# A change to a kernel

A Trainium2 kernel in raw Bass. Each change is traced through the code before it is run; then its result is given, and at the end why.

## The inputs

From the reference program:

~~~python
kernel_name = 'mk_decoder_postln_d2_seqx_r4_0848f8'
~~~

The reference program's inputs, by name, type and shape:

~~~text
x: float32 [4, 512, 256]
ctx_1024: float32 [4, 512, 256]
mask_BxSxS2_ik0: int32 [4, 512, 512]
L0_attn_W_qkv: float32 [256, 3072]
L0_attn_W_out: float32 [1024, 256]
L0_attn_b_out: float32 [256]
L0_xattn_Wq: float32 [256, 256]
L0_xattn_bq: float32 [256]
L0_xattn_Wk: float32 [256, 256]
L0_xattn_bk: float32 [256]
L0_xattn_Wv: float32 [256, 256]
L0_xattn_bv: float32 [256]
L0_xattn_rel_pos_emb: float32 [255, 16]
L0_ffn_gate_w: float32 [8, 256]
L0_ffn_w1: float32 [8, 1024, 256]
L0_ffn_w2: float32 [8, 256, 1024]
L0_ffn_w3: float32 [8, 1024, 256]
L1_attn_norm_w: float32 [4, 256]
L1_attn_W_in: float32 [4, 1024, 256]
L1_attn_conv_w: float32 [4, 512, 4]
L1_attn_conv_b: float32 [4, 512]
L1_attn_W_x: float32 [4, 96, 512]
L1_attn_W_dt: float32 [4, 512, 64]
L1_attn_b_dt: float32 [4, 512]
L1_attn_A_log: float32 [4, 512, 16]
L1_attn_D: float32 [4, 512]
L1_attn_W_out: float32 [4, 256, 512]
L1_xattn_qkv_w: float32 [768, 256]
L1_xattn_qkv_b: float32 [768]
L1_xattn_sa_out_w: float32 [256, 256]
L1_xattn_sa_out_b: float32 [256]
L1_xattn_in_proj_w: float32 [768, 256]
L1_xattn_in_proj_b: float32 [768]
L1_xattn_mha_out_w: float32 [256, 256]
L1_xattn_mha_out_b: float32 [256]
L1_xattn_lin1_w: float32 [1024, 256]
L1_xattn_lin1_b: float32 [1024]
L1_xattn_lin2_w: float32 [256, 1024]
L1_xattn_lin2_b: float32 [256]
L1_xattn_ln1_g: float32 [256]
L1_xattn_ln1_b: float32 [256]
L1_xattn_ln2_g: float32 [256]
L1_xattn_ln2_b: float32 [256]
L1_xattn_ln3_g: float32 [256]
L1_xattn_ln3_b: float32 [256]
L1_ffn_w_gate: float32 [1024, 256]
L1_ffn_w_up: float32 [1024, 256]
L1_ffn_w_down: float32 [256, 1024]
~~~

## The kernel

This version passes the check below. Parts that the changes do not touch are left out, as marked.

~~~python
import math
from contextlib import ExitStack
import concourse.bass as bass
from concourse import mybir
F32 = mybir.dt.float32
BF16 = mybir.dt.bfloat16
I32 = mybir.dt.int32
ALU = mybir.AluOpType
ACT = mybir.ActivationFunctionType
AX = mybir.AxisListType
P = 128
EXPERT = 6144
NT_MOE = 39
# ... lines 14 to 40 stand in the diff
         "z0", "z1", "z2", "z3", "t0", "t1", "xi0", "xi1", "xi2", "xi3")
# ... lines 42 to 50 left out
(R_ABO, R_BBV, R_SAB, R_L1G, R_L1B, R_INBV, R_MHAB, R_L2G, R_L2B, R_LIN2B, R_L3G, R_L3B) = range(12)
C_VB, C_QB, C_KB, C_L1B, C_BQ, C_BK, C_POS, C_N = 0, 2, 4, 6, 14, 18, 22, 26
M_CW, M_CB, M_DTB, M_D, M_NW, M_A, M_N = 0, 16, 20, 24, 28, 30, 94
ARENA = 47116
ROUND = 1.5 * 2.0 ** 23
LN64 = math.log(64.0)
def decoder(nc, d, out):
    B, S, D = d["x"].shape
    T = S // P
    KC = D // P
    NL = 4
    DI = 512
    NS = 16
    F = 1024
    FC = F // P
    NE = 8
    CI = DI // P
    with ExitStack() as ctx:
        def sb(name, shape, dt=F32):
            return ctx.enter_context(nc.sbuf_tensor(name, shape, dt))
        def sem(name):
            return ctx.enter_context(nc.semaphore(name))
        PS = ctx.enter_context(nc.psum_tensor("PS", [P, 8, 512], F32))
        ident = sb("ident", [P, P])
        ones = sb("ones", [P, P])
        sel = sb("sel", [P, NS], BF16)
        epsc = sb("epsc", [P, 1])
        pri = sb("pri", [P, NE])
        cols = sb("cols", [P, C_N])
        mcol = sb("mcol", [P, NL, M_N])
        gateW = sb("gateW", [P, KC, NE])
        wgu = sb("wgu", [P, KC, 2 * F], BF16)
        wdn = sb("wdn", [P, FC, D], BF16)
        wred = sb("wred", [P, 4])
        wmean = sb("wmean", [P, 4])
# ... lines 86 to 100 left out
        qs_e = sb("qs_e", [P, 2])
        qb_b = sb("qb_b", [P, 2, 4])
        qb_e = sb("qb_e", [P, 2, KC])
# ... lines 104 to 136 left out
        l_e = sb("l_e", [P, NT_MOE])
# ... lines 138 to 144 stand in the diff
                self.at = at
            def __call__(self, shape, dt=F32):
                words = 1
                for n in shape[1:]:
                    words *= n
                if dt == BF16:
                    words //= 2
                v = AR[0:shape[0], self.at:self.at + words]
                if dt != F32:
                    v = v.bitcast(dt)
                self.at += words
                assert self.at <= ARENA, self.at
                if len(shape) == 3:
                    v = v.rearrange("p (a b) -> p a b", a=shape[1])
                if len(shape) == 4:
                    v = v.rearrange("p (a b c) -> p a b c", a=shape[1], b=shape[2])
                if len(shape) == 5:
                    v = v.rearrange("p (a b c e) -> p a b c e", a=shape[1], b=shape[2], c=shape[3])
                return v
        def wv(at, kc, n):
            return AR[:, at:at + kc * n].rearrange("p (c n) -> p c n", c=kc)
        ar = Arena(33552)
        X = ar([P, T, D])
        XT = ar([P, KC, S])
# ... lines 169 to 176 stand in the diff
        a_qT = ar([P, 8, 512])
        b_kT_at = ar.at
# ... lines 179 to 183 left out
        ar = Arena(b_kT_at)
# ... lines 185 to 187 left out
        ar = Arena(40720)
        a_V = ar([P, T, F])
        b_V = ar([P, T, 512])
        ar = Arena(40720)
        b_S = ar([P, 2, 2, 512])
        b_oT = ar([P, 4, 512])
        ar = Arena(5120)
        w_raw = ar([P, EXPERT])
        ar = Arena(12288)
        xw = [ar([P, EXPERT]) for k in range(3)]
        ar = Arena(40720)
# ... lines 199 to 203 left out
        ar = Arena(34316)
        c_b = [ar([P, 3, T, D]) for b in range(B)]
        mWin, mWx, mWdt, dgc = wv(0, KC, 2 * DI), wv(2048, CI, P), AR[0:64, 2560:3072], wv(3072, 16, P)
        ar = Arena(5120)
# ... lines 208 to 219 left out
        R_all = ar([P, B, T, D])
# ... lines 221 to 224 left out
        assert ar.at == 34316
# ... lines 226 to 228 left out
        m_cb = ar([P, 4, 512])
# ... lines 230 to 256 stand in the diff
        ld_a = sem("ld_a")
        ld_b = sem("ld_b")
        ld_raw = sem("ld_raw")
        ld_ex = [sem(f"ld_ex{k}") for k in range(3)]
# ... lines 261 to 268 stand in the diff
                                            sem("lists"), sem("places"))
# ... lines 270 to 272 left out
        ld_e = sem("ld_e")
# ... lines 274 to 276 left out
        const_set = sem("const_set")
# ... lines 278 to 284 stand in the diff
        dve_own_x = sem("dve_own_x")
        act_own_x = sem("act_own_x")
        pj_ps, pj_ev = sem("pj_ps"), sem("pj_ev")
        tm_ps, tm_ev = sem("tm_ps"), sem("tm_ev")
        tr_ps, tr_a, tr_v = sem("tr_ps"), sem("tr_a"), sem("tr_v")
        ln_mv, ln_std, ln_out = sem("ln_mv"), sem("ln_std"), sem("ln_out")
# ... lines 291 to 303 left out
                                                             sem("d_hc"), sem("d_y"), sem("d_dd"), sem("d_yz"))
# ... lines 305 to 311 stand in the diff
# ... lines 312 to 314 left out
        wqkv = wv(W_QKV, KC, 3 * F)
        waout = wv(W_AOUT, FC, D)
        wbq, wbk, wbv = wv(W_BQ, KC, 512), wv(W_BK, KC, 512), wv(W_BV, KC, D)
        winp = wv(W_INP, KC, 3 * D)
        wval, wsa, wmha = wv(W_VAL, KC, D), wv(W_SA, KC, D), wv(W_MHA, KC, D)
        wlin1, wlin2 = wv(W_LIN1, KC, F), wv(W_LIN2, FC, D)
# ... lines 321 to 325 left out
        class Own:
            def __init__(self, eng, s, base, per):
                self.eng, self.s, self.base, self.per, self.n = eng, s, base * per, per, 0
            def mark(self, ins):
                self.n += 1
                ins.then_inc(self.s, 1)
                return self.n
            def wait(self, n=None):
                self.eng.wait_ge(self.s, self.base + (self.n if n is None else n))
            def link(self, ins):
                self.mark(ins)
                self.wait()
            def close(self):
                assert self.n == self.per, (self.s.name, self.n, self.per)
        @block.sync
        def _(sp):
# ... lines 342 to 410 left out
            def c_spread(j, n):
                if 4 * j + n // 4 > 0:
                    sp.wait_ge(d_hc, 2 * (N_STATE * j + n - 3))
                sp.dma_start(m_cb[:, n % 4, :], d["cs"][j % 2][n:n + 1, :].to_broadcast([P, 512])).then_inc(ld_c[n % 4], 16)
            def e_loads():
                sp.dma_start(winp, kmaj(d["winp"])).then_inc(ld_e, 16)
                sp.dma_start(wval, kmaj(d["wval"])).then_inc(ld_e, 16)
                sp.dma_start(wsa, kmaj(d["wsa"])).then_inc(ld_e, 16)
# ... lines 419 to 424 stand in the diff
                for n in range(N_STATE):
# ... lines 426 to 429 left out
                    if n == 1 and i == N_ITEM - 1:
# ... lines 431 to 436 stand in the diff
                        sp.wait_ge(sh_ps, turn(i, "dt3") + 1)
                        weights(l + 1, "x")
                    if n == 13 and b == 0 and l > 0:
# ... lines 440 to 461 stand in the diff
            pool.memset(sel[:], 0.0).then_inc(const_set, 1)
            pool.memset(ones[:], 1.0).then_inc(const_set, 1)
            pool.memset(epsc[:], 1e-5).then_inc(const_set, 1)
            pool.memset(nround[:], -ROUND).then_inc(const_set, 1)
            pool.memset(upper[:], 1.0).then_inc(const_set, 1)
            pool.memset(R, 0.0).then_inc(const_set, 1)
# ... lines 468 to 498 left out
            def scale(b, at, n, probs):
                s0 = AT(b, at)
                for i in range(n):
                    pool.wait_ge(den_ok, s0 + i + 1)
                    pool.tensor_tensor(probs[:, i % 4], probs[:, i % 4],
                                       rden[:, i % 4, :].rearrange("p (q o) -> p q o", o=1).to_broadcast([P, 2, 512]),
                                       ALU.mult).then_inc(scaled, 1)
# ... lines 506 to 598 left out
            for i in range(N_ITEM):
                for w in range(N_STEP):
# ... lines 601 to 608 stand in the diff
            act.activation(mcol[:, :, M_A:M_N], mcol[:, :, M_A:M_N], ACT.Exp).then_inc(act_set, 1)
            act.wait_ge(pads, 5)
            act.activation(ln_0[:], ln_0[:], ACT.Exp, scale=-1.0).then_inc(ln0_ok, 1)
            act.wait_ge(ln0_ok, 1)
            act.activation(ln_0[:], ln_0[:], ACT.Ln, bias=1.0).then_inc(ln0_ok, 1)
            act.wait_ge(ln0_ok, 2)
            act.activation(n_ln0[:], ln_0[:], ACT.Copy, scale=-(1.0 + 2.0 ** -21)).then_inc(ln0_ok, 1)
            def tr_ev(u, dst, base):
                act.wait_ge(tr_ps, TR(base, u) + 1)
                act.activation(dst, PS[:, 6, :].rearrange("p (t q) -> p t q", q=P)
# ... lines 619 to 629 stand in the diff
                act.wait_ge(ln_mv, LN(b, i) + 1)
                act.activation(std[:], mv[:, :, 1], ACT.Sqrt, bias=epsc[:, 0:1]).then_inc(ln_std, 1)
            def attend(b, at, n, src, zero_key, probs, pT):
                s0, g0 = AT(b, at), GT(b, at // 4)
                for i in range(n + LAG):
                    if i < n:
# ... lines 636 to 640 left out
                        for q in range(2):
                            ins = act.activation(probs[:, i % 4, q, :], src(i, q), ACT.Exp,
                                                 bias=nm[:, i % 4, q:q + 1], accum_out=sm[:, i % 4, q:q + 1])
# ... lines 644 to 837 left out
            for i in range(N_ITEM):
                for w in range(N_STEP):
# ... lines 840 to 844 left out
                    if w == 8:
# ... lines 846 to 884 stand in the diff
            pe.wait_ge(dve_set, 1)
            def tr(b, u, src, c0=0, ln=None):
                if u:
                    pe.wait_ge(tr_a, TR(b, u))
                    pe.wait_ge(tr_v, TR(b, u))
                for t in range(T):
                    if ln is not None:
                        pe.wait_ge(ln_out, LN(b, ln) * T + t + 1)
                    for c in range(KC):
# ... lines 894 to 910 stand in the diff
                s0, g0, o0 = AT(b, at), GT(b, at // 4), OT(b, ot)
# ... lines 912 to 977 left out
            def attention(b):
# ... lines 979 to 985 left out
                for t in range(T):
                    tm(b, TM_AO + t, a_oT, t, waout, kc=FC)
                for t in range(T):
                    tm(b, TM_BV + t, CT, t, wbv)
                tr(b, TR_LNA, X, ln=0)
                pe.wait_ge(tr_a, TR.one(b, TR_LNB))
# ... lines 992 to 999 stand in the diff
                        ins = pe.transpose(PS[:, t, m * P:(m + 1) * P], b_oT[:, m, t * P:(t + 1) * P], ident[:])
                    ins.then_inc(bo_ps, 1)
                tr(b, TR_LNB, X, ln=1)
                pe.wait_ge(tr_a, TR.one(b, TR_CB))
                pe.wait_ge(tr_v, TR.one(b, TR_CB))
# ... lines 1005 to 1159 left out
                add_up(W)
# ... lines 1161 to 1233 stand in the diff
            for g in range(4):
# ... lines 1235 to 1238 left out
            v.tensor_tensor(cols[:, C_BQ:C_BQ + 4], cols[:, C_BQ:C_BQ + 4], cols[:, C_POS:C_POS + 4], ALU.add).then_inc(r_init, 1)
# ... lines 1240 to 1251 left out
            def settle():
                v.sem_inc(passed, 1)
            def bc(row, t=T):
                return rep[:, row:row + 1, :].to_broadcast([P, t, D])
            def tr_ev(b, u, dst):
                v.wait_ge(tr_ps, TR(b, u) + 1)
# ... lines 1258 to 1264 stand in the diff
                own.link(ins)
                settle()
                for t in range(T):
                    ins = v.bn_aggr(mv[:, t, :], bst[:, t, :])
                ins.then_inc(ln_mv, 1)
# ... lines 1270 to 1556 left out
            for hf in range(2):
# ... lines 1558 to 1637 stand in the diff
    from concourse.bass_utils import run_bass_kernel_spmd as run
# ... lines 1639 to 1651 left out
    rep = np.stack([g["L0_attn_b_out"], g["L0_xattn_bv"], g[L1 + "sa_out_b"], g[L1 + "ln1_g"], g[L1 + "ln1_b"],
# ... lines 1653 to 1655 left out
    cols = np.concatenate([pcol(g[L1 + "qkv_b"][512:768]), pcol(inb[0:256]), pcol(inb[256:512]), pcol(g[L1 + "lin1_b"]),
                           pcol(strips(g["L0_xattn_bq"], 1)), pcol(strips(g["L0_xattn_bk"], 1)), pcol(strips(pos, 1))], 1)
# ... lines 1658 to 1689 left out
~~~

## The check

Each version is built for the chip and then run in the instruction-level simulator with its race detector on. The run must end, and the outputs must be finite and agree with the reference within bounds. A version can fail by a data race, a semaphore race, a deadlock, NaN or inf, wrong values, a read of memory that it has not written, or a refusal by the build. The simulator fills memory that was never written with NaN and refuses most reads of bytes that still belong to an earlier tile.

## Change 1, to the kernel above

~~~diff
--- before.py
+++ after.py
@@ -14,27 +14,39 @@
 CAP = 2048
 W_QKV, W_AOUT, W_BQ, W_BK, W_BV = 0, 6144, 8192, 9216, 10240
 W_INP, W_VAL, W_SA, W_MHA, W_LIN1, W_LIN2 = 0, 1536, 2048, 2560, 3072, 5120
-PJ_A, PJ_BK, PJ_BQ, PJ_EV, PJ_EK, PJ_EQ, PJ_L1, PJ_N = 0, 16, 20, 24, 26, 28, 30, 38
-TM_AV, TM_AO, TM_BV, TM_SA, TM_EV, TM_MHA, TM_L2, TM_N = 0, 8, 12, 16, 20, 24, 28, 32
+PJ_A, PJ_BK, PJ_BQ, PJ_EK, PJ_EV, PJ_EQ, PJ_L1, PJ_N = 0, 16, 20, 24, 26, 28, 30, 38
+TM_AV, TM_AO, TM_BV, TM_EV, TM_SA, TM_MHA, TM_L2, TM_N = 0, 8, 12, 16, 20, 24, 28, 32
 TR_X, TR_C, TR_LNA, TR_LNB, TR_CB, TR_LND, TR_E1, TR_E2, TR_N = 0, 1, 2, 3, 4, 5, 6, 7, 8
 LN_D, LN_N = 2, 9
 AT_A, AT_B, AT_E, AT_N = 0, 32, 64, 80
 OT_A, OT_B, OT_E, OT_N = 0, 8, 12, 14
 LAG = 3
+F_LAG = 2
+Q_WIDE = 2
+class Two:
+    def __init__(self, r, p):
+        self.r, self.p, self.b = r, p, 2 * r + p
 class Count:
-    def __init__(self, n, p, batches=4):
+    def __init__(self, n, p, starts=None, batches=4):
         self.n, self.p, self.first = n, p, batches * p
+        self.starts = tuple(starts or (p,)) + (n,)
     def one(self, b, u):
         return b * self.p + u
     def two(self, b, u):
-        return b * (self.n - self.p) + (self.first + u - self.p)
+        k = max(i for i, at in enumerate(self.starts[:-1]) if at <= u)
+        at, end = self.starts[k:k + 2]
+        return self.first + b.r * 2 * (self.n - self.p) + 2 * (at - self.p) + b.p * (end - at) + (u - at)
     def __call__(self, b, u):
         return self.one(b, u) if u < self.p else self.two(b, u)
-PJ, TM, TR = Count(PJ_N, PJ_EV), Count(TM_N, TM_SA), Count(TR_N, TR_CB)
+PJ = Count(PJ_N, PJ_EK, (PJ_EK, PJ_EV, PJ_EQ, PJ_L1))
+TM = Count(TM_N, TM_EV, (TM_EV, TM_SA, TM_MHA, TM_L2))
+TR = Count(TR_N, TR_CB, (TR_CB, TR_LND, TR_E1, TR_E2))
 AT, GT, OT = Count(AT_N, AT_E), Count(AT_N // 4, AT_E // 4), Count(OT_N, OT_E)
 class LnCount:
     def __call__(self, b, i):
-        return b * 2 + i if i < 2 else b + 8 if i == 2 else b * 6 + (9 + i)
+        return b * 2 + i if i < 2 else b + 8 if i == 2 else 12 + b.r * 12 + (i - 3) * 2 + b.p
+def place(count, b, u, m):
+    return count(b, u) % m if isinstance(b, Two) else u % m
 LN = LnCount()
 N_LAYER, N_BATCH, N_ITEM, N_STATE, N_STEP = 4, 4, 16, 16, 32
 TURNS = ("cv0", "cv1", "cv2", "cv3", "o0", "o1", "xp", "o2", "dt0", "dt1", "dt2", "dt3", "o3",
@@ -138,7 +150,11 @@
         l_r = sb("l_r", [P, NT_MOE])
         e_list = sb("e_list", [P, NT_MOE], I32)
         r_list = sb("r_list", [P, NT_MOE], I32)
-        fq = sb("fq", [P, T, 8])
+        fq = [sb(f"fq{p}", [P, T, 8]) for p in range(2)]
+        bst_e = [sb(f"bst_e{p}", [P, T, 6]) for p in range(2)]
+        mv_e = [sb(f"mv_e{p}", [P, T, 2]) for p in range(2)]
+        std_e = [sb(f"std_e{p}", [P, T]) for p in range(2)]
+        rstd_e = [sb(f"rstd_e{p}", [P, T]) for p in range(2)]
         AR = sb("AR", [P, ARENA])
         class Arena:
             def __init__(self, at):
@@ -169,8 +185,6 @@
         CT = ar([P, KC, S])
         R = ar([P, T, D])
         rep = ar([P, 12, D])
-        c_x = ar([P, T, D])
-        ctx_b = ar([P, T, D])
         ar = Arena(10752)
         probs = ar([P, 4, 2, 512])
         pT = [ar([P, 2, 4, 512]) for k in range(2)]
@@ -230,27 +244,39 @@
         dgd = ar([P, CI, P])
         m_u = [m_u0, wv(13324 + 512, 2, 512)]
         ar = Arena(7168)
-        e_probs = ar([P, 4, 2, 512])
+        rep_e = ar([P, 12, D])
         e_pT0 = ar([P, 2, 4, 512])
         assert ar.at <= 15884
-        ar = Arena(7168)
-        s_f1 = ar([P, FC, 512])
-        assert ar.at <= 15884
+        ar = Arena(10240)
+        first_x, first_c = [], []
+        for p in range(2):
+            first_x.append(ar([P, T, D]))
+            first_c.append(ar([P, T, D]))
         ar = Arena(19980)
-        s_vT = ar([P, KC, 512])
-        s_qT = ar([P, 2 * KC, 512])
-        s_kT = ar([P, KC, 512])
-        s_V = ar([P, T, D])
-        s_oT = ar([P, KC, 512])
+        s_vT = [ar([P, KC, 512]) for p in range(2)]
+        s_qT = [ar([P, Q_WIDE * KC, 512]) for p in range(2)]
+        s_kT = [ar([P, KC, 512]) for p in range(2)]
+        s_V = [ar([P, T, D]) for p in range(2)]
+        at_probs = ar.at
+        e_probs = ar([P, 4, 2, 512])
         e_pT = [e_pT0, ar([P, 2, 4, 512])]
-        assert ar.at <= 33552
-        ar = Arena(7168)
-        f_q = ar([P, T, D])
-        f_xT = ar([P, KC, 512], BF16)
+        e_X = [ar([P, T, D]) for p in range(2)]
+        at_xt = ar.at
+        e_XT = [ar([P, KC, S]) for p in range(2)]
+        e_CT = [ar([P, KC, S]) for p in range(2)]
+        e_R = [ar([P, T, D]) for p in range(2)]
+        s_oT = s_vT
+        ar = Arena(at_probs)
+        s_f1 = [ar([P, FC, 512]) for p in range(2)]
+        ar = Arena(at_xt)
+        f_h = ar([P, 4, F])
+        ar = Arena(19980)
+        f_q = [ar([P, T, D]) for p in range(2)]
+        f_xT = [ar([P, KC, 512], BF16) for p in range(2)]
         f_sg = ar([P, 2, 512])
-        f_h = ar([P, T, F])
-        f_hT = ar([P, FC, 512], BF16)
-        assert ar.at <= 15884
+        f_hT = ar([P, 4, FC, P], BF16)
+        c_x = lambda b: first_x[b.p] if b.r == 0 else e_R[b.p]
+        ctx_b = lambda b: first_c[b.p] if b.r == 0 else s_kT[b.p].rearrange("p c n -> p (c n)").rearrange("p (t n) -> p t n", t=T)
         ld_const = sem("ld_const")
         ld_x = sem("ld_x")
         ld_msk = sem("ld_msk")
@@ -261,8 +287,8 @@
         ld_tok = [sem(f"ld_tok{k}") for k in range(3)]
         st_y = [sem(f"st_y{k}") for k in range(3)]
         st_x1, zeroed, scattered = sem("st_x1"), sem("zeroed"), sem("scattered")
-        ld_x1, ld_cb, gathered = sem("ld_x1"), sem("ld_cb"), [sem(f"gathered{k}") for k in range(4)]
-        st_x2, ld_x2, ld_rep = sem("st_x2"), sem("ld_x2"), sem("ld_rep")
+        ld_x1, ld_cb, gathered = sem("ld_x1"), [sem(f"ld_cb{p}") for p in range(2)], [sem(f"gathered{k}") for k in range(4)]
+        st_x2, ld_x2, ld_rep = sem("st_x2"), [sem(f"ld_x2{p}") for p in range(2)], sem("ld_rep")
         st_c, ld_c = sem("st_c"), [sem(f"ld_c{k}") for k in range(4)]
         ld_wdt = sem("ld_wdt")
         top_ok, rank_ps, slot_ok, lists, places = (sem("top_ok"), sem("rank_ps"), sem("slot_ok"),
@@ -278,7 +304,7 @@
         act_set = sem("act_set")
         dve_set = sem("dve_set")
         wmean_ps = sem("wmean_ps")
-        st_out = sem("st_out")
+        st_out = [sem(f"st_out{p}") for p in range(2)]
         dve_own = sem("dve_own")
         dve_own_m = sem("dve_own_m")
         dve_own_e = sem("dve_own_e")
@@ -305,7 +331,7 @@
         f_gu, f_sgd, f_hd = sem("f_gu"), sem("f_sgd"), sem("f_hd")
         f_ht, f_hta, f_o, f_acc = sem("f_ht"), sem("f_hta"), sem("f_o"), sem("f_acc")
         passed = sem("passed")
-        f_tr, f_trv, f_hq = sem("f_tr"), sem("f_trv"), sem("f_hq")
+        f_tr, f_trv, f_xv, f_hq = sem("f_tr"), sem("f_trv"), sem("f_xv"), sem("f_hq")
         block = ctx.enter_context(nc.Block())
         ORDER = (1, 2, 3, 0)
         def head(j, q, per):
@@ -419,6 +445,9 @@
                 sp.dma_start(wmha, kmaj(d["wmha"])).then_inc(ld_e, 16)
                 sp.dma_start(wlin1, kmaj(d["wlin1"])).then_inc(ld_e, 16)
                 sp.dma_start(wlin2, kmaj(d["wlin2"])).then_inc(ld_e, 16)
+            def pair_loads(b):
+                sp.dma_start(c_x(b), d["x2"][b.b].rearrange("(t p) n -> p t n", p=P)).then_inc(ld_x2[b.p], 16)
+                sp.dma_start(ctx_b(b), d["ctx"][b.b].rearrange("(t p) n -> p t n", p=P)).then_inc(ld_cb[b.p], 16)
             c_out(0)
             for i in range(N_ITEM):
                 l, b = i // B, i % B
@@ -431,6 +460,9 @@
                         sp.wait_ge(d_delta, 2 * N_ITEM)
                         sp.wait_ge(sh_ps, turn(i - 1, "z3") + 1)
                         e_loads()
+                        sp.dma_start(rep_e, d["rep"].rearrange("(o r) n -> o r n", o=1).to_broadcast([P, 12, D])).then_inc(ld_rep, 16)
+                        sp.wait_ge(st_x2, 16 * B)
+                        pair_loads(Two(0, 0))
                     if n == 11 and i + 1 < N_ITEM:
                         c_out(i + 1)
                     if n == 12 and (i + 1) % B == B - 1 and l + 1 < NL:
@@ -440,22 +472,18 @@
                         sp.wait_ge(sh_ps, turn(i, "o3") + 1)
                         weights(l, "out")
             sp.wait_ge(sh_ev, turn(N_ITEM, "o3") + 1)
-            sp.dma_start(c_x, d["x2"][0:1].rearrange("o (t p) n -> p (o t) n", p=P)).then_inc(ld_x2, 16)
-            sp.dma_start(ctx_b, d["ctx"][0:1].rearrange("o (t p) n -> p (o t) n", p=P)).then_inc(ld_cb, 16)
-            sp.dma_start(rep, d["rep"].rearrange("(o r) n -> o r n", o=1).to_broadcast([P, 12, D])).then_inc(ld_rep, 16)
-            def next_loads(b):
-                sp.wait_ge(tr_ps, TR.two(b, TR_LND) + 1)
-                sp.sem_inc(passed, 1)
-                sp.dma_start(c_x, d["x2"][bass.ds(b + 1, 1)].rearrange("o (t p) n -> p (o t) n", p=P)).then_inc(ld_x2, 16)
-                sp.dma_start(ctx_b, d["ctx"][bass.ds(b + 1, 1)].rearrange("o (t p) n -> p (o t) n", p=P)).then_inc(ld_cb, 16)
+            pair_loads(Two(0, 1))
             def store(b):
                 sp.wait_ge(ln_out, LN(b, LN_N - 1) * T + T)
-                sp.dma_start(out[bass.ds(b, 1)].rearrange("o (t p) n -> p (o t) n", p=P), X).then_inc(st_out, 16)
-            with sp.Fori(0, B - 1) as b:
-                next_loads(b)
-                store(b)
-            store(B - 1)
-            sp.wait_ge(st_out, B * 16)
+                sp.dma_start(out[b.b].rearrange("(t p) n -> p t n", p=P), e_X[b.p]).then_inc(st_out[b.p], 16)
+            for p in range(2):
+                sp.wait_ge(ln_mv, LN(Two(0, p), 7) + 1)
+                pair_loads(Two(1, p))
+            for r in range(B // 2):
+                for p in range(2):
+                    store(Two(r, p))
+            for p in range(2):
+                sp.wait_ge(st_out[p], B // 2 * 16)
         @block.gpsimd
         def _(pool):
             pool.memset(ident[:], 0.0).then_inc(const_set, 1)
@@ -601,8 +629,9 @@
                     weighted(N_STEP * i + w)
                     if i + 1 < N_ITEM:
                         start_of(i, w)
-            with pool.Fori(0, B) as b:
-                scale(b, AT_E, 16, e_probs)
+            for r in range(B // 2):
+                for p in range(2):
+                    scale(Two(r, p), AT_E, 16, e_probs)
         @block.scalar
         def _(act):
             act.wait_ge(ld_const, 64)
@@ -619,11 +648,11 @@
                                if len(dst.shape) == 3 else PS[:, 6, :], ACT.Copy).then_inc(tr_a, 1)
             def pj(b, u, dst, func=ACT.Copy, scale=1.0, bias=0.0):
                 act.wait_ge(pj_ps, PJ(b, u) + 1)
-                act.activation(dst, PS[:, u % 4, :], func, bias=bias, scale=scale).then_inc(pj_ev, 1)
+                act.activation(dst, PS[:, place(PJ, b, u, 4), :], func, bias=bias, scale=scale).then_inc(pj_ev, 1)
             def pj_q(b, u, qT, c, nc, scale, bias):
                 act.wait_ge(pj_ps, PJ(b, u) + 1)
                 for k in range(2):
-                    ins = act.activation(qT[:, k * nc + c, :], PS[:, u % 4, :], ACT.Identity,
+                    ins = act.activation(qT[:, k * nc + c, :], PS[:, place(PJ, b, u, 4), :], ACT.Identity,
                                          bias=bias[:, k, c:c + 1], scale=scale[:, k:k + 1])
                 ins.then_inc(pj_ev, 1)
             def ln(b, i):
@@ -846,39 +875,65 @@
                         silus(i)
                     if i + 2 < N_ITEM:
                         opening(i, w)
-            with act.Fori(0, B) as b:
-                tr_ev(TR_CB, CT[:, 0, :], b)
-                ln(b, 3)
-                tr_ev(TR_LND, XT[:, 0, :], b)
-                for c in range(KC):
-                    pj(b, PJ_EV + c, s_vT[:, c, :], ACT.Identity, bias=cols[:, C_VB + c:C_VB + c + 1])
-                for c in range(KC):
-                    pj(b, PJ_EK + c, s_kT[:, c, :], ACT.Identity, bias=cols[:, C_KB + c:C_KB + c + 1])
-                ln(b, 4)
-                tr_ev(TR_E1, XT[:, 0, :], b)
-                for c in range(KC):
-                    pj_q(b, PJ_EQ + c, s_qT, c, KC, qs_e, qb_e)
-                attend(b, AT_E, 16, lambda i, q: PS[:, 2 * (i % 2) + q, :], False, e_probs, e_pT)
-                ln(b, 5)
-                tr_ev(TR_E2, XT[:, 0, :], b)
-                for c in range(FC):
-                    pj(b, PJ_L1 + c, s_f1[:, c, :], ACT.Relu, bias=cols[:, C_L1B + c:C_L1B + c + 1])
-                ln(b, 6)
-                ln(b, 7)
-                for t in range(T + 1):
-                    for i in range(2 * t, 2 * t + 2) if t < T else ():
-                        act.wait_ge(f_gu, b * 8 + i + 1)
-                        if i >= 2:
-                            act.wait_ge(f_hd, b * 8 + i - 1)
-                        act.activation(f_sg[:, i % 2, :], PS[:, 2 * (i % 2), :], ACT.Silu,
-                                       scale=fq[:, t, 2:3]).then_inc(f_sgd, 1)
-                    if t:
-                        act.wait_ge(f_ht, b * T + t)
+            def ln_e(b, i):
+                act.wait_ge(ln_mv, LN(b, i) + 1)
+                act.activation(std_e[b.p][:], mv_e[b.p][:, :, 1], ACT.Sqrt, bias=epsc[:, 0:1]).then_inc(ln_std, 1)
+            def bit_ffn(pair):
+                k0 = pair[0].r * 8
+                for k in range(8 + F_LAG):
+                    if k < 8:
+                        t, b = k // 2, pair[k % 2]
+                        for i in range(2):
+                            n = (k0 + k) * 2 + i
+                            act.wait_ge(f_gu, n + 1)
+                            if n >= 2:
+                                act.wait_ge(f_hd, n - 1)
+                            act.activation(f_sg[:, i, :], PS[:, 2 * i, :], ACT.Silu, scale=fq[b.p][:, t, 2:3]).then_inc(f_sgd, 1)
+                    if k >= F_LAG:
+                        n = k0 + k - F_LAG
+                        act.wait_ge(f_ht, n + 1)
+                        if n >= 4:
+                            act.wait_ge(f_o, n - 3)
                         for g in range(2):
-                            ins = act.activation(f_hT[:, 4 * g:4 * g + 4, (t - 1) * P:t * P],
+                            ins = act.activation(f_hT[:, n % 4, 4 * g:4 * g + 4, :],
                                                  PS[:, 4 + g, :].rearrange("p (c q) -> p c q", q=P), ACT.Copy)
                         ins.then_inc(f_hta, 1)
-                ln(b, 8)
+            for r in range(B // 2):
+                pair = (Two(r, 0), Two(r, 1))
+                for b in pair:
+                    tr_ev(TR_CB, e_CT[b.p][:, 0, :], b)
+                for b in pair:
+                    for c in range(KC):
+                        pj(b, PJ_EK + c, s_kT[b.p][:, c, :], ACT.Identity, bias=cols[:, C_KB + c:C_KB + c + 1])
+                for b in pair:
+                    ln_e(b, 3)
+                for b in pair:
+                    tr_ev(TR_LND, e_XT[b.p][:, 0, :], b)
+                for b in pair:
+                    for c in range(KC):
+                        pj(b, PJ_EV + c, s_vT[b.p][:, c, :], ACT.Identity, bias=cols[:, C_VB + c:C_VB + c + 1])
+                for b in pair:
+                    ln_e(b, 4)
+                for b in pair:
+                    tr_ev(TR_E1, e_XT[b.p][:, 0, :], b)
+                for b in pair:
+                    for c in range(KC):
+                        pj_q(b, PJ_EQ + c, s_qT[b.p], c, KC, qs_e, qb_e)
+                for b in pair:
+                    attend(b, AT_E, 16, lambda i, q: PS[:, 2 * (i % 2) + q, :], False, e_probs, e_pT)
+                for b in pair:
+                    ln_e(b, 5)
+                for b in pair:
+                    tr_ev(TR_E2, e_XT[b.p][:, 0, :], b)
+                for b in pair:
+                    for c in range(FC):
+                        pj(b, PJ_L1 + c, s_f1[b.p][:, c, :], ACT.Relu, bias=cols[:, C_L1B + c:C_L1B + c + 1])
+                for i in (6, 7):
+                    for b in pair:
+                        ln_e(b, i)
+                bit_ffn(pair)
+                for b in pair:
+                    ln_e(b, 8)
         @block.tensor
         def _(pe):
             pe.wait_ge(const_set, 22)
@@ -894,17 +949,17 @@
                         ins = pe.transpose(PS[:, 6 + c, t * P:(t + 1) * P], src[:, t, (c0 + c) * P:(c0 + c + 1) * P], ident[:])
                 ins.then_inc(tr_ps, 1)
             def pj(b, u, w, xT, c, kc=KC, p0=0):
-                if u - p0 >= 4:
+                if u - p0 >= 4 or isinstance(b, Two):
                     pe.wait_ge(pj_ev, PJ(b, u) - 3)
                 for k in range(kc):
-                    ins = pe.matmul(PS[:, u % 4, :], w[:, k, c * P:(c + 1) * P], xT[:, k, :],
+                    ins = pe.matmul(PS[:, place(PJ, b, u, 4), :], w[:, k, c * P:(c + 1) * P], xT[:, k, :],
                                     start=k == 0, stop=k == kc - 1)
                 ins.then_inc(pj_ps, 1)
             def tm(b, u, xT, t, w, kc=KC, n0=0, n=D):
                 if u >= 2:
                     pe.wait_ge(tm_ev, TM(b, u) - 1)
                 for k in range(kc):
-                    ins = pe.matmul(PS[:, 4 + u % 2, 0:n], xT[:, k, t * P:(t + 1) * P], w[:, k, n0:n0 + n],
+                    ins = pe.matmul(PS[:, 4 + place(TM, b, u, 2), 0:n], xT[:, k, t * P:(t + 1) * P], w[:, k, n0:n0 + n],
                                     start=k == 0, stop=k == kc - 1)
                 ins.then_inc(tm_ps, 1)
             def attend(b, at, n, qT, kT, V, per, ot, probs, pT, between=None):
@@ -992,8 +1047,8 @@
                 pe.wait_ge(tr_v, TR.one(b, TR_LNB))
                 for c in range(4):
                     pj(b, PJ_BQ + c, wbq, XT, c)
-                pe.wait_ge(pj_ev, PJ.one(b, PJ_EV))
-                pe.wait_ge(tm_ev, TM.one(b, TM_SA))
+                pe.wait_ge(pj_ev, PJ.one(b, PJ_EK))
+                pe.wait_ge(tm_ev, TM.one(b, TM_EV))
                 attend(b, AT_B, 32, b_qT, b_kT, b_V, 4, OT_B, probs, pT)
                 for t in range(T):
                     for m in range(4):
@@ -1161,73 +1216,96 @@
             for w in O_SLOT:
                 end_of(N_ITEM, w)
             pe.wait_ge(sh_ev, turn(N_ITEM, "o3") + 1)
-            with pe.Fori(0, B) as b:
-                pe.wait_ge(ld_cb, (b + 1) * 16)
-                pe.wait_ge(f_acc, b * T)
-                pe.sem_inc(passed, 1)
-                tr(b, TR_CB, ctx_b)
-                pe.wait_ge(tr_a, TR.two(b, TR_LND))
-                pe.wait_ge(tr_v, TR.two(b, TR_LND))
-                tr(b, TR_LND, X, ln=3)
-                pe.wait_ge(tr_a, TR.two(b, TR_E1))
-                pe.wait_ge(tr_v, TR.two(b, TR_E1))
-                pe.wait_ge(ld_e, 96)
-                for c in range(KC):
-                    pj(b, PJ_EV + c, wval, XT, c, p0=PJ_EV)
-                pe.wait_ge(pj_ev, PJ.two(b, PJ_EK))
-                for t in range(T):
-                    tm(b, TM_SA + t, s_vT, t, wsa)
-                for c in range(KC):
-                    pj(b, PJ_EK + c, winp[:, :, D:2 * D], CT, c, p0=PJ_EV)
-                for t in range(T):
-                    tm(b, TM_EV + t, CT, t, winp, n0=2 * D)
-                tr(b, TR_E1, R, ln=4)
-                pe.wait_ge(tr_a, TR.two(b, TR_E2))
-                pe.wait_ge(tr_v, TR.two(b, TR_E2))
-                for c in range(KC):
-                    pj(b, PJ_EQ + c, winp, XT, c)
-                pe.wait_ge(pj_ev, PJ.two(b, PJ_L1))
-                pe.wait_ge(tm_ev, TM.two(b, TM_MHA))
-                attend(b, AT_E, 16, s_qT, s_kT, s_V, 4, OT_E, e_probs, e_pT)
-                for t in range(T):
-                    tm(b, TM_MHA + t, s_oT, t, wmha)
-                tr(b, TR_E2, R, ln=5)
-                pe.wait_ge(tr_a, TR.two(b, TR_N))
-                pe.wait_ge(tr_v, TR.two(b, TR_N))
-                for c in range(FC):
-                    pj(b, PJ_L1 + c, wlin1, XT, c)
-                pe.wait_ge(pj_ev, PJ.two(b, PJ_N))
-                for t in range(T):
-                    tm(b, TM_L2 + t, s_f1, t, wlin2, kc=FC)
-                pe.wait_ge(f_tr, (b * 2 + 1) * 1)
-                for c in range(KC):
-                    for t in range(T):
-                        ins = pe.transpose(PS[:, 6 + c, t * P:(t + 1) * P], f_q[:, t, c * P:(c + 1) * P], ident[:])
-                ins.then_inc(f_trv, 1)
-                pe.wait_ge(f_tr, (b * 2 + 2) * 1)
-                for t in range(T + 1):
-                    for i in range(2 * t, 2 * t + 2) if t < T else ():
-                        if i >= 2:
-                            pe.wait_ge(f_hd, b * 8 + i - 1)
-                        for g in range(2):
-                            for k in range(KC):
-                                ins = pe.matmul(PS[:, 2 * (i % 2) + g, :], f_xT[:, k, t * P:(t + 1) * P],
-                                                wgu[:, k, g * F + i % 2 * 512:g * F + (i % 2 + 1) * 512],
-                                                start=k == 0, stop=k == KC - 1)
-                        ins.then_inc(f_gu, 1)
-                    if t:
-                        pe.wait_ge(f_hq, b * T + t)
+            def tr_free(b, u):
+                pe.wait_ge(tr_a, TR(b, u) + 1)
+                pe.wait_ge(tr_v, TR(b, u) + 1)
+            def bit_ffn(pair):
+                k0 = pair[0].r * 8
+                for b in pair:
+                    pe.wait_ge(f_tr, b.b + 1)
+                    if b.b:
+                        pe.wait_ge(f_xv, b.b)
+                    for c in range(KC):
+                        for t in range(T):
+                            ins = pe.transpose(PS[:, 6 + c, t * P:(t + 1) * P], f_q[b.p][:, t, c * P:(c + 1) * P], ident[:])
+                    ins.then_inc(f_trv, 1)
+                pe.wait_ge(f_xv, pair[1].b + 1)
+                for k in range(8 + F_LAG):
+                    if k < 8:
+                        t, b = k // 2, pair[k % 2]
+                        for i in range(2):
+                            n = (k0 + k) * 2 + i
+                            if n >= 2:
+                                pe.wait_ge(f_hd, n - 1)
+                            for g in range(2):
+                                for kc in range(KC):
+                                    ins = pe.matmul(PS[:, 2 * i + g, :], f_xT[b.p][:, kc, t * P:(t + 1) * P],
+                                                    wgu[:, kc, g * F + i * 512:g * F + (i + 1) * 512],
+                                                    start=kc == 0, stop=kc == KC - 1)
+                            ins.then_inc(f_gu, 1)
+                    if k >= F_LAG:
+                        n = k0 + k - F_LAG
+                        pe.wait_ge(f_hq, n + 1)
                         for c in range(FC):
                             ins = pe.transpose(PS[:, 4 + c // 4, (c % 4) * P:(c % 4 + 1) * P],
-                                               f_h[:, t - 1, c * P:(c + 1) * P], ident[:])
+                                               f_h[:, n % 4, c * P:(c + 1) * P], ident[:])
                         ins.then_inc(f_ht, 1)
-                        pe.wait_ge(f_hta, b * T + t)
-                        if t > 2:
-                            pe.wait_ge(f_acc, b * T + t - 2)
+                        pe.wait_ge(f_hta, n + 1)
+                        if k - F_LAG >= 2:
+                            pe.wait_ge(f_acc, n - 1)
                         for c in range(FC):
-                            ins = pe.matmul(PS[:, 6 + (t - 1) % 2, 0:D], f_hT[:, c, (t - 1) * P:t * P], wdn[:, c, :],
+                            ins = pe.matmul(PS[:, 6 + n % 2, 0:D], f_hT[:, n % 4, c, :], wdn[:, c, :],
                                             start=c == 0, stop=c == FC - 1)
                         ins.then_inc(f_o, 1)
+            pe.wait_ge(ld_e, 96)
+            for r in range(B // 2):
+                pair = (Two(r, 0), Two(r, 1))
+                if r:
+                    pe.wait_ge(f_acc, r * 8)
+                for b in pair:
+                    pe.wait_ge(ld_cb[b.p], (r + 1) * 16)
+                    tr(b, TR_CB, ctx_b(b))
+                for b in pair:
+                    tr_free(b, TR_CB)
+                    for c in range(KC):
+                        pj(b, PJ_EK + c, winp[:, :, D:2 * D], e_CT[b.p], c)
+                for b in pair:
+                    for t in range(T):
+                        tm(b, TM_EV + t, e_CT[b.p], t, winp, n0=2 * D)
+                for b in pair:
+                    tr(b, TR_LND, e_X[b.p], ln=3)
+                for b in pair:
+                    tr_free(b, TR_LND)
+                    for c in range(KC):
+                        pj(b, PJ_EV + c, wval, e_XT[b.p], c)
+                for b in pair:
+                    pe.wait_ge(pj_ev, PJ(b, PJ_EV + 1) + 1)
+                    for t in range(T):
+                        tm(b, TM_SA + t, s_vT[b.p], t, wsa)
+                for b in pair:
+                    tr(b, TR_E1, e_R[b.p], ln=4)
+                for b in pair:
+                    tr_free(b, TR_E1)
+                    for c in range(KC):
+                        pj(b, PJ_EQ + c, winp, e_XT[b.p], c)
+                pe.wait_ge(pj_ev, PJ(pair[1], PJ_EQ + 1) + 1)
+                pe.wait_ge(tm_ev, TM(pair[1], TM_SA + 3) + 1)
+                for b in pair:
+                    attend(b, AT_E, 16, s_qT[b.p], s_kT[b.p], s_V[b.p], 4, OT_E, e_probs, e_pT)
+                for b in pair:
+                    for t in range(T):
+                        tm(b, TM_MHA + t, s_oT[b.p], t, wmha)
+                for b in pair:
+                    tr(b, TR_E2, e_R[b.p], ln=5)
+                for b in pair:
+                    tr_free(b, TR_E2)
+                    for c in range(FC):
+                        pj(b, PJ_L1 + c, wlin1, e_XT[b.p], c)
+                for b in pair:
+                    pe.wait_ge(pj_ev, PJ(b, PJ_L1 + FC - 1) + 1)
+                    for t in range(T):
+                        tm(b, TM_L2 + t, s_f1[b.p], t, wlin2, kc=FC)
+                bit_ffn(pair)
         @block.vector
         def _(v):
             v.wait_ge(ld_const, 64)
@@ -1258,7 +1336,7 @@
                 v.tensor_copy(dst, PS[:, 7, :]).then_inc(tr_v, 1)
             def tm_wait(b, u):
                 v.wait_ge(tm_ps, TM(b, u) + 1)
-                return PS[:, 4 + u % 2, :]
+                return PS[:, 4 + place(TM, b, u, 2), :]
             def ln(b, i, own, buf, g=None, beta=None):
                 for t in range(T):
                     ins = v.bn_stats(bst[:, t, :], buf[:, t, :])
@@ -1558,80 +1636,144 @@
                 gated(N_ITEM - 1, hf)
             for t in range(T):
                 residual(N_ITEM, t)
+            own = Own(v, dve_own_e, 0, 0)
+            def bias_e(row):
+                return rep_e[:, row:row + 1, :].to_broadcast([P, T, D])
+            def ln_a(b, i, buf):
+                for t in range(T):
+                    ins = v.bn_stats(bst_e[b.p][:, t, :], buf[:, t, :])
+                own.link(ins)
+                for t in range(T):
+                    ins = v.bn_aggr(mv_e[b.p][:, t, :], bst_e[b.p][:, t, :])
+                ins.then_inc(ln_mv, 1)
+            def ln_b(b, i, buf, g=None, beta=None):
+                m, rs = mv_e[b.p], rstd_e[b.p]
+                v.wait_ge(ln_std, LN(b, i) + 1)
+                own.link(v.reciprocal(rs[:], std_e[b.p][:]))
+                if g is None:
+                    for t in range(T):
+                        v.tensor_scalar(buf[:, t, :], buf[:, t, :], m[:, t, 0:1], rs[:, t:t + 1],
+                                        ALU.subtract, ALU.mult).then_inc(ln_out, 1)
+                else:
+                    for t in range(T):
+                        ins = v.scalar_tensor_tensor(out=buf[:, t, :], in0=buf[:, t, :], scalar=m[:, t, 0:1],
+                                                     in1=rep_e[:, g, :], op0=ALU.subtract, op1=ALU.mult)
+                    own.link(ins)
+                    for t in range(T):
+                        v.scalar_tensor_tensor(out=buf[:, t, :], in0=buf[:, t, :], scalar=rs[:, t:t + 1],
+                                               in1=rep_e[:, beta, :], op0=ALU.mult, op1=ALU.add).then_inc(ln_out, 1)
+            def done(b, i):
+                v.wait_ge(ln_out, LN(b, i) * T + T)
+            def sum_up(b, u, add, row):
+                for t in range(T):
+                    src = tm_wait(b, u + t)
+                    v.tensor_tensor(e_R[b.p][:, t, :], src[:, 0:D], add[:, t, :], ALU.add).then_inc(tm_ev, 1)
+                v.wait_ge(tm_ev, TM(b, u + T - 1) + 1)
+                own.link(v.tensor_tensor(e_R[b.p], e_R[b.p], bias_e(row), ALU.add))
+            def quantised(b):
+                f = fq[b.p]
+                own.link(v.tensor_reduce(f[:, :, 0:1], e_X[b.p], AX.X, ALU.max, apply_absolute_value=True))
+                own.link(v.tensor_scalar(f[:, :, 0], f[:, :, 0], 1e-5, 1.0 / 127.0, ALU.max, ALU.mult))
+                own.link(v.reciprocal(f[:, :, 1], f[:, :, 0]))
+                v.tensor_scalar(f[:, :, 2], f[:, :, 0], wmean[:, 0:1], None, ALU.mult)
+                v.tensor_scalar(f[:, :, 3], f[:, :, 0], wmean[:, 1:2], None, ALU.mult)
+                for t in range(T):
+                    ins = v.tensor_scalar(f_q[b.p][:, t, :], e_X[b.p][:, t, :], f[:, t, 1:2], ROUND, ALU.mult, ALU.add)
+                own.link(ins)
+                v.tensor_scalar(f_q[b.p], f_q[b.p], -ROUND, 127.0, ALU.add, ALU.min).then_inc(f_tr, 1)
+            def bit_ffn(pair):
+                k0 = pair[0].r * 8
+                for b in pair:
+                    quantised(b)
+                for b in pair:
+                    v.wait_ge(f_trv, b.b + 1)
+                    v.tensor_copy(f_xT[b.p][:, 0, :], PS[:, 6, :])
+                    v.tensor_copy(f_xT[b.p][:, 1, :], PS[:, 7, :]).then_inc(f_xv, 1)
+                for k in range(8 + F_LAG):
+                    if k < 8:
+                        t, b = k // 2, pair[k % 2]
+                        n = k0 + k
+                        f, h = fq[b.p], f_h[:, n % 4, :]
+                        if n >= 4:
+                            v.wait_ge(f_ht, n - 3)
+                        for i in range(2):
+                            v.wait_ge(f_sgd, n * 2 + i + 1)
+                            v.scalar_tensor_tensor(out=h[:, i * 512:(i + 1) * 512], in0=PS[:, 2 * i + 1, :], scalar=f[:, t, 3:4],
+                                                   in1=f_sg[:, i, :], op0=ALU.mult, op1=ALU.mult).then_inc(f_hd, 1)
+                        v.wait_ge(f_hd, n * 2 + 2)
+                        own.link(v.tensor_reduce(f[:, t, 4:5], h, AX.X, ALU.max, apply_absolute_value=True))
+                        own.link(v.tensor_scalar(f[:, t, 4:5], f[:, t, 4:5], 1e-5, 1.0 / 127.0, ALU.max, ALU.mult))
+                        own.link(v.reciprocal(f[:, t, 5:6], f[:, t, 4:5]))
+                        v.tensor_scalar(f[:, t, 6:7], f[:, t, 4:5], wmean[:, 2:3], None, ALU.mult)
+                        own.link(v.tensor_scalar(h, h, f[:, t, 5:6], ROUND, ALU.mult, ALU.add))
+                        v.tensor_scalar(h, h, -ROUND, 127.0, ALU.add, ALU.min).then_inc(f_hq, 1)
+                    if k >= F_LAG:
+                        n = k0 + k - F_LAG
+                        t, b = (k - F_LAG) // 2, pair[k % 2]
+                        v.wait_ge(f_o, n + 1)
+                        v.scalar_tensor_tensor(out=e_X[b.p][:, t, :], in0=PS[:, 6 + n % 2, 0:D], scalar=fq[b.p][:, t, 6:7],
+                                               in1=e_X[b.p][:, t, :], op0=ALU.mult, op1=ALU.add).then_inc(f_acc, 1)
+                v.wait_ge(f_acc, k0 + 8)
             v.wait_ge(ld_rep, 16)
-            with v.Fori(0, B) as b:
-                own = Own(v, dve_own_e, b, OWN_B)
-                tr_ev(b, TR_CB, CT[:, 1, :])
-                v.wait_ge(st_out, b * 16)
-                v.sem_inc(passed, 1)
-                v.wait_ge(ld_x2, (b + 1) * 16)
-                v.sem_inc(passed, 1)
-                own.link(v.tensor_tensor(X, c_x, R_all[:, bass.ds(b, 1)].rearrange("p o t n -> p (o t) n"), ALU.add))
-                ln(b, 3, own, X)
-                tr_ev(b, TR_LND, XT[:, 1, :])
-                for t in range(T):
-                    src = tm_wait(b, TM_SA + t)
-                    v.tensor_tensor(R[:, t, :], src[:, 0:D], X[:, t, :], ALU.add).then_inc(tm_ev, 1)
-                v.wait_ge(tm_ev, TM.two(b, TM_EV))
-                own.link(v.tensor_tensor(R, R, bc(R_SAB), ALU.add))
-                ln(b, 4, own, R, R_L1G, R_L1B)
-                for t in range(T):
-                    src = tm_wait(b, TM_EV + t)
-                    v.tensor_tensor(s_V[:, t, :], src[:, 0:D], rep[:, R_INBV, :], ALU.add).then_inc(tm_ev, 1)
-                tr_ev(b, TR_E1, XT[:, 1, :])
-                attend(b, AT_E, 16, own, 4, OT_E, False, s_oT, False, e_pT)
-                for t in range(T):
-                    src = tm_wait(b, TM_MHA + t)
-                    v.tensor_tensor(R[:, t, :], src[:, 0:D], R[:, t, :], ALU.add).then_inc(tm_ev, 1)
-                v.wait_ge(tm_ev, TM.two(b, TM_L2))
-                own.link(v.tensor_tensor(R, R, bc(R_MHAB), ALU.add))
-                ln(b, 5, own, R, R_L2G, R_L2B)
-                tr_ev(b, TR_E2, XT[:, 1, :])
-                for t in range(T):
-                    src = tm_wait(b, TM_L2 + t)
-                    v.tensor_tensor(R[:, t, :], src[:, 0:D], R[:, t, :], ALU.add).then_inc(tm_ev, 1)
-                v.wait_ge(tm_ev, TM.two(b, TM_N))
-                own.link(v.tensor_tensor(R, R, bc(R_LIN2B), ALU.add))
-                ln(b, 6, own, R, R_L3G, R_L3B)
-                own.link(v.tensor_tensor(X, X, R, ALU.add))
-                ln(b, 7, own, X)
-                own.link(v.tensor_reduce(fq[:, :, 0:1], X, AX.X, ALU.max, apply_absolute_value=True))
-                own.link(v.tensor_scalar(fq[:, :, 0], fq[:, :, 0], 1e-5, 1.0 / 127.0, ALU.max, ALU.mult))
-                own.link(v.reciprocal(fq[:, :, 1], fq[:, :, 0]))
-                own.link(v.tensor_scalar(fq[:, :, 2], fq[:, :, 0], wmean[:, 0:1], None, ALU.mult))
-                own.link(v.tensor_scalar(fq[:, :, 3], fq[:, :, 0], wmean[:, 1:2], None, ALU.mult))
-                for t in range(T):
-                    ins = v.tensor_scalar(f_q[:, t, :], X[:, t, :], fq[:, t, 1:2], ROUND, ALU.mult, ALU.add)
-                own.link(ins)
-                v.tensor_scalar(f_q, f_q, -ROUND, 127.0, ALU.add, ALU.min).then_inc(f_tr, 1)
-                v.wait_ge(f_trv, b + 1)
-                v.tensor_copy(f_xT[:, 0, :], PS[:, 6, :])
-                v.tensor_copy(f_xT[:, 1, :], PS[:, 7, :]).then_inc(f_tr, 1)
-                for t in range(T + 1):
-                    if t < T:
-                        for i in range(2 * t, 2 * t + 2):
-                            v.wait_ge(f_sgd, b * 8 + i + 1)
-                            v.scalar_tensor_tensor(out=f_h[:, t, i % 2 * 512:(i % 2 + 1) * 512],
-                                                   in0=PS[:, 2 * (i % 2) + 1, :], scalar=fq[:, t, 3:4],
-                                                   in1=f_sg[:, i % 2, :], op0=ALU.mult, op1=ALU.mult).then_inc(f_hd, 1)
-                        v.wait_ge(f_hd, b * 8 + 2 * t + 2)
-                        own.link(v.tensor_reduce(fq[:, t, 4:5], f_h[:, t, :], AX.X, ALU.max, apply_absolute_value=True))
-                        own.link(v.tensor_scalar(fq[:, t, 4:5], fq[:, t, 4:5], 1e-5, 1.0 / 127.0, ALU.max, ALU.mult))
-                        own.link(v.reciprocal(fq[:, t, 5:6], fq[:, t, 4:5]))
-                        own.link(v.tensor_scalar(fq[:, t, 6:7], fq[:, t, 4:5], wmean[:, 2:3], None, ALU.mult))
-                        own.link(v.tensor_scalar(f_h[:, t, :], f_h[:, t, :], fq[:, t, 5:6], ROUND, ALU.mult, ALU.add))
-                        v.tensor_scalar(f_h[:, t, :], f_h[:, t, :], -ROUND, 127.0, ALU.add, ALU.min).then_inc(f_hq, 1)
-                    if t:
-                        v.wait_ge(f_o, b * T + t)
-                        v.scalar_tensor_tensor(out=X[:, t - 1, :], in0=PS[:, 6 + (t - 1) % 2, 0:D],
-                                               scalar=fq[:, t - 1, 6:7], in1=X[:, t - 1, :],
-                                               op0=ALU.mult, op1=ALU.add).then_inc(f_acc, 1)
-                v.wait_ge(f_acc, (b + 1) * T)
-                ln(b, 8, own, X)
-                own.close()
+            for r in range(B // 2):
+                pair = (Two(r, 0), Two(r, 1))
+                for b in pair:
+                    tr_ev(b, TR_CB, e_CT[b.p][:, 1, :])
+                for b in pair:
+                    if r:
+                        v.wait_ge(st_out[b.p], r * 16)
+                    v.wait_ge(ld_x2[b.p], (r + 1) * 16)
+                    own.link(v.tensor_tensor(e_X[b.p], c_x(b), R_all[:, b.b], ALU.add))
+                    ln_a(b, 3, e_X[b.p])
+                for b in pair:
+                    ln_b(b, 3, e_X[b.p])
+                for b in pair:
+                    for t in range(T):
+                        src = tm_wait(b, TM_EV + t)
+                        v.tensor_tensor(s_V[b.p][:, t, :], src[:, 0:D], rep_e[:, R_INBV, :], ALU.add).then_inc(tm_ev, 1)
+                for b in pair:
+                    done(b, 3)
+                    tr_ev(b, TR_LND, e_XT[b.p][:, 1, :])
+                for b in pair:
+                    sum_up(b, TM_SA, e_X[b.p], R_SAB)
+                    ln_a(b, 4, e_R[b.p])
+                for b in pair:
+                    ln_b(b, 4, e_R[b.p], R_L1G, R_L1B)
+                for b in pair:
+                    done(b, 4)
+                    tr_ev(b, TR_E1, e_XT[b.p][:, 1, :])
+                for b in pair:
+                    attend(b, AT_E, 16, own, 4, OT_E, False, s_oT[b.p], False, e_pT)
+                for b in pair:
+                    sum_up(b, TM_MHA, e_R[b.p], R_MHAB)
+                    ln_a(b, 5, e_R[b.p])
+                for b in pair:
+                    ln_b(b, 5, e_R[b.p], R_L2G, R_L2B)
+                for b in pair:
+                    done(b, 5)
+                    tr_ev(b, TR_E2, e_XT[b.p][:, 1, :])
+                for b in pair:
+                    sum_up(b, TM_L2, e_R[b.p], R_LIN2B)
+                    ln_a(b, 6, e_R[b.p])
+                for b in pair:
+                    ln_b(b, 6, e_R[b.p], R_L3G, R_L3B)
+                for b in pair:
+                    done(b, 6)
+                    own.link(v.tensor_tensor(e_X[b.p], e_X[b.p], e_R[b.p], ALU.add))
+                    ln_a(b, 7, e_X[b.p])
+                for b in pair:
+                    ln_b(b, 7, e_X[b.p])
+                for b in pair:
+                    done(b, 7)
+                bit_ffn(pair)
+                for b in pair:
+                    ln_a(b, 8, e_X[b.p])
+                for b in pair:
+                    ln_b(b, 8, e_X[b.p])
+                for b in pair:
+                    done(b, 8)
 OWN_A = 142
 OWN_M = 26
-OWN_B = 46
 def kernel(**a):
     import numpy as np
     import concourse.bacc as bacc
~~~

### Trace

1. Hunks in order.
 - Constants: EK now precedes EV in `PJ_*`, and EV precedes SA in `TM_*`. `Two`, `Count.starts` and `place` are new, and `LnCount` is re-indexed.
 - SBUF: `fq`, `bst_e`, `mv_e`, `std_e` and `rstd_e` are doubled per parity. The old `c_x`/`ctx_b` storage is dropped and the late-phase arena is laid out again.
 - Semaphores: `ld_cb`, `ld_x2`, `st_out` become pairs and `f_xv` is new.
 - Sync: `rep_e` and the loads for Two(0,0) move into the last item; `pair_loads` and the stores are unrolled.
 - Pool, ACT, PE and DVE: the `Fori` over b becomes two rounds of interleaved pairs, with `bit_ffn` lagged by 2.

2. Arena sums, in words per partition, with T=4, D=256, KC=2, FC=8. `rep_e` is 7168..10240 and `e_pT0` is 10240..14336. `first_x/first_c` take 10240..14336. From 19980: `s_vT` to 22028, `s_qT` to 26124, `s_kT` to 28172, `s_V` to 30220, `e_probs` to 34316, `e_pT[1]` to 38412, `e_X` to 40460, `e_XT` to 42508, `e_CT` to 44556, `e_R` to 46604. The limit 47116 holds. The new small tiles add well under 1 KiB.

3. Does `e_probs` at 30220..34316 cover `R_all`, whose arena ends at `assert ar.at == 34316`? `R_all` is 4096 words. Old e-phase asserts stop at 15884 and restart at 19980, a gap of exactly 4096. The old loop read `R_all` in every batch, so that gap is the consistent home. Its exact line order is left out. No overlap follows from the printed sums.

4. Aliases. `s_f1` is 30220..38412, exactly `e_probs` plus `e_pT[1]`. `f_h` is 40460..44556, exactly `e_XT` plus `e_CT`. `f_q` reaches 22028, `f_xT` 23052, `f_sg` 24076, `f_hT` 26124, just short of `s_kT`. Thus the round-1 context load into `s_kT` does not meet the round-0 FFN buffers.

5. Counting. `PJ`: p=24, first=96. Round 0: EK 96..99, EV 100..103, EQ 104..107, L1 108..123; round 1 starts at 96+28=124. The wait `PJ(b, u) - 3` releases the bank of unit index-4. `TM`: p=16, first=64; EV 64..71, SA 72..79, MHA 80..87, L2 88..95, next round 96. `TR`: first=16, CB 16,17, LND 18,19, E1 20,21, E2 22,23. For the second CB transpose PE waits for 17, which is the first one evacuated by both engines. All engines issue in that same pair order.

6. `LN`: earlier use ends at 11. LN 3 gives 12,13; LN 7 gives 20,21; LN 8 gives 22,23; round 1 starts at 24. The DVE order of `ln_a` and `ln_b` for the pair matches. The first store waits for ln_out 22*4+4=92, the last write of that batch.

7. Is there a cycle at the start of a round? PE transposes CB twice and projects EK. ACT evacuates EK, then does both `ln_e(3)`. DVE does `ln_a(3)`, `ln_b(3)`, and then evacuates EV. PE issues EV after EK, so ACT is never held by an EV bank. LND needs ln_out 3, already given. SA needs `pj_ev` for EV, which ACT does before `ln_e(4)`. The chain moves forward.

8. Attention back to back. PE first waits for all EQ evacuations and all SA ones, and `tr_free` for E1 covers banks 6 and 7. The interior of `attend` is left out. The old code ran `tm(b, TM_MHA + t, s_oT, ...)` straight after it, so it had to end with the outputs evacuated; two calls in succession then start clean. The numbers 16 (probabilities), 4 (groups) and 2 (outputs) per call keep every modulo slot aligned.

9. Aliasing of `e_pT0` with `first_x/first_c`: DVE reads `first_x` in the LN 3 add and PE transposes `first_c` before EK; the first pT write follows LN 4 and EQ. Ordered by `ln_out` and `pj_ps`. `s_oT = s_vT` is written after SA consumed it, since the SA `tm_ev` wait precedes attention.

10. FFN lag. At k=2 PE issues gate/up n=4,5 with waits f_hd 3 and 4, produced by DVE at k=1. It then waits f_hq 1, transposes to banks 4,5, and waits f_hta 1. ACT at k=2 does its silus, waits f_ht 1 and releases it. DVE at k=4 waits f_ht 1, already met. At k=4 PE waits f_acc 1, done by DVE at k=2. At k=9 PE handles n=7 with f_acc 6. No cycle appears.

11. PSUM in the FFN. Banks 6,7 hold the `f_q` transposes; the second batch waits `f_xv` b.b and the first down matmul waits `f_xv` pair[1]+1. Bank 6+n%2 is reused after `f_acc` n-1. Banks 4,5 are rewritten only after `f_hta` n. Round 1 waits `f_acc` 8 before CB touches 6,7. Slots of `f_h` wait f_ht n-3 and slots of `f_hT` wait f_o n-3, both four deep.

12. Same-engine reads on DVE. The Trainium skill's Vector page says the drain does not make a read-after-write safe. Removed links concern `f[:, :, 2]`, `f[:, :, 3]` and `f[:, t, 6:7]`. Each is followed by a linked instruction on the strict FIFO before its reader: `f[3]` by the `f_q` link, `f[6]` by the `h` link. The in-place `h` and `f_q` steps keep their link. `ln_b` reads mean after `ln_std`, which follows `ln_mv`.

13. Round-1 loads. SP waits ln_mv 21 for p=0 and 22 for p=1; by then the `e_X += e_R` add is linked, and attention no longer reads `s_kT`. `ctx_b` then lies in `s_kT[p]`, rewritten by EK evacuation only after both CB transposes on PE. `c_x` in `e_R` is read before SA writes it. `e_X` reuse waits `st_out[b.p] >= 16`. Each semaphore has one load in flight.

14. Early loads in item 15. `rep_e` and the first x2/ctx pair now land in 7168..12288 at n==1, behind `d_delta` 32 and `sh_ps` of the z3 turn. The former versions waited for the end of all items. Are those words dead? The occupants in the arena from 5120 are in left-out lines. The late load for p=1 begins at 12288; that one is kept after the final `sh_ev` wait. DRAM x2 is covered by `st_x2 >= 16 * B`. This place cannot be closed from printed lines, and nothing printed contradicts it.

15. Weighing: counts, aliases, bank reuse and lag all close. The riskiest new access is the DMA into 7168..12288 during the last item, gated by `sp.wait_ge(d_delta, 2 * N_ITEM)` and the z3 wait. If it failed it would be a data race. The likelier outcome is that the version passes.

Verdict before the run: it passes the check (chance of passing: 77 in 100).

### Result

The version passed the check. It also gave the right result on a Trainium2 chip.

## Why change 1 passed

A near version deadlocked:

~~~text
DeadlockException: Deadlock detected!
simulate(): machine quiescent with 10 timeline(s) still parked — deadlock:
  Core 0: ACT waits for DVE, DVE waits for PE, PE waits for ACT.
  The program has branches, so an instruction said to be still to come may never run.
  Core 0: ACT is stuck at I-4215 (Activation, kernel.py:671): smax (Sem175) is 32 and must be >= 33. DVE I-18424 (TensorScalarPtr, kernel.py:1382) adds 1 on each pass of its loop, and DVE is stuck in that loop at I-19121; 191 more instructions would add to it.
[cut]
~~~

From that version to this one:

~~~diff
--- before.py
+++ after.py
@@ -1048,6 +1048,6 @@
                 for c in range(4):
                     pj(b, PJ_BQ + c, wbq, XT, c)
-                pe.wait_ge(pj_ev, PJ.one(b, PJ_EV))
-                pe.wait_ge(tm_ev, TM.one(b, TM_SA))
+                pe.wait_ge(pj_ev, PJ.one(b, PJ_EK))
+                pe.wait_ge(tm_ev, TM.one(b, TM_EV))
                 attend(b, AT_B, 32, b_qT, b_kT, b_V, 4, OT_B, probs, pT)
                 for t in range(T):
~~~

The easiest place to break lies outside the new pair code, in `attention(b)`. There PE waits for every first-phase evacuation before `attend(b, AT_B, ...)`. The change swaps EK with EV and EV with SA: `PJ_EK` is now 24 and `PJ_EV` 26, `TM_EV` 16 and `TM_SA` 20. The counts per batch stay 24 and 16. So `PJ.one(b, PJ_EK)` is 24b+24 and `TM.one(b, TM_EV)` is 16b+16, exactly what the units up to batch b supply.

The near version kept `PJ.one(b, PJ_EV)` and `TM.one(b, TM_SA)`. With the new constants these ask for 24b+26 and 16b+20: two and four increments more than the work ahead of the wait supplies. The rule comes from the code: a wait on an engine that must itself issue the work behind the missing increments never ends.

The message fits batch 0. `smax` is 32, the 32 `AT_A` units, and ACT needs 33, the first `AT_B` unit. DVE waits for PE, which has not issued its scores. PE waits for ACT; that this is the `pj_ev` wait is likely, since the cut message does not name it. It is the earlier of the two lines that differ. With those waits corrected, the run completed in the simulator and separately gave the right result on the chip.

The trace in hindsight. The pass was reached without examining the line that the near version broke: step 1 omits the renamed waits before `attend(b, AT_B, ...)`. Step 5 holds the needed values, `PJ` p=24 and `TM` p=16, but does not apply them to those waits. Steps 5, 7, 10 and 11 do the work for the pair code, and their counts recompute.

Step 3 placed `R_all` by inference, step 8 rested on the left-out interior of `attend`, and step 14 stayed open over the left-out occupants of 7168..12288. The simulator pass settles these doubts for the checker, including its race detector. The chip gave the right result, which does not by itself prove that no race is possible there.

To carry over. When a change reorders numbered units whose constants also serve as "end of phase" thresholds, recompute every wait that uses those constants, in untouched phases too. Compare each with the increments that can arrive before it.
